# A change to a kernel

A Trainium2 kernel in Tile. Each change is traced through the code before it is run; then its result is given, and at the end why.

## The inputs

From the reference program:

~~~python
kernel_name = 'mk_cond_seq_d1_seqx_r2_3b6518'
_drawn_inputs = setup_inputs
def setup_inputs(seed: int=0):
    np.random.seed(seed)
    _w = jnp.asarray
    def _rec_inputs():
        import jax
        import jax.numpy as jnp
        _rk = jax.random.key(seed)
        x = -0.000125 + 0.9999 * jax.random.normal(jax.random.fold_in(_rk, 1), (4, 1024, 1024), jnp.float32)
        _lenS = 1024 - jax.random.randint(jax.random.fold_in(_rk, 7), (4,), 0, max(1, 1024 // 4) + 1, jnp.int32)
        _lenS2 = 1024 - jax.random.randint(jax.random.fold_in(_rk, 8), (4,), 0, max(1, 1024 // 4) + 1, jnp.int32)
        cond_2048 = 0.00782532 + 1.00527 * jax.random.normal(jax.random.fold_in(_rk, 11), (4, 1024), jnp.float32)
        return (x, cond_2048)
    x, cond_2048 = _rec_inputs()
    def _L0_cond_setup():
        import jax, jax.numpy as jnp
        import numpy as np
        B, T, LATENT, FFN, TEMB = (4, 2048, 128, 512, 1024)
        D = 8 * LATENT
        LN_EPS = 1e-05
        def _layernorm(h, g, b):
            mu = jnp.mean(h, axis=-1, keepdims=True)
            var = jnp.mean(jnp.square(h - mu), axis=-1, keepdims=True)
            return (h - mu) * jax.lax.rsqrt(var + LN_EPS) * g + b
        key = jax.random.key(seed)
        ks = jax.random.split(key, 12)
        s1 = 1.0 / np.sqrt(LATENT)
        s2 = 1.0 / np.sqrt(FFN)
        sd = 1.0 / np.sqrt(D)
        st = 1.0 / np.sqrt(TEMB)
        return {'x': jax.random.normal(ks[0], (B, T, D), dtype=jnp.float32), 'emb': jax.random.normal(ks[1], (B, TEMB), dtype=jnp.float32), 'W1': jax.random.uniform(ks[2], (8, LATENT, FFN), jnp.float32, -s1, s1), 'b1': jax.random.uniform(ks[3], (8, FFN), jnp.float32, -s1, s1), 'W2': jax.random.uniform(ks[4], (8, FFN, LATENT), jnp.float32, -s2, s2), 'b2': jax.random.uniform(ks[5], (8, LATENT), jnp.float32, -s2, s2), 'emb_W': jax.random.uniform(ks[6], (TEMB, 2 * D), jnp.float32, -st, st), 'emb_b': jax.random.uniform(ks[7], (2 * D,), jnp.float32, -st, st), 'ln_g': jnp.ones((D,), jnp.float32), 'ln_b': jnp.zeros((D,), jnp.float32), 'out_W': jax.random.uniform(ks[8], (D, D), jnp.float32, -sd, sd), 'out_b': jax.random.uniform(ks[9], (D,), jnp.float32, -sd, sd)}
    _L0_cond_all = _L0_cond_setup()
    _L0_cond_in = {k: v for k, v in _L0_cond_all.items() if k in ('W1', 'b1', 'W2', 'b2', 'emb_W', 'emb_b', 'ln_g', 'ln_b', 'out_W', 'out_b')}
    del _L0_cond_all
    return {'x': x, 'cond_2048': cond_2048, 'L0_cond_W1': _L0_cond_in['W1'], 'L0_cond_b1': _L0_cond_in['b1'], 'L0_cond_W2': _L0_cond_in['W2'], 'L0_cond_b2': _L0_cond_in['b2'], 'L0_cond_emb_W': _L0_cond_in['emb_W'], 'L0_cond_emb_b': _L0_cond_in['emb_b'], 'L0_cond_ln_g': _L0_cond_in['ln_g'], 'L0_cond_ln_b': _L0_cond_in['ln_b'], 'L0_cond_out_W': _L0_cond_in['out_W'], 'L0_cond_out_b': _L0_cond_in['out_b']}
def setup_inputs(seed=0):
    import zlib
    import numpy as np
    out = dict(_drawn_inputs(seed))
    spreads = {'L0_cond_ln_g': (1.0, 0.2), 'L0_cond_ln_b': (0.0, 0.1)}
    factors = {'L0_cond_emb_b': 6.371, 'L0_cond_out_b': 3.407}
    for name, (base, spread) in spreads.items():
        noise = np.random.default_rng([zlib.crc32(name.encode()), seed]).standard_normal(out[name].shape)
        drawn = base * np.exp(spread * noise) if base else spread * noise
        out[name] = jnp.asarray(drawn.astype(out[name].dtype))
    for name, factor in factors.items():
        out[name] = (out[name] * factor).astype(out[name].dtype)
    return out
~~~

## The kernel

This version passes the check below.

~~~python
from contextlib import ExitStack
import numpy as np
import concourse.bass as bass
import concourse.tile as tile
from concourse import mybir
from concourse._compat import with_exitstack
from concourse.masks import make_identity
F32 = mybir.dt.float32
FR = mybir.dt.float32r
AF = mybir.ActivationFunctionType
ALU = mybir.AluOpType
P = 128
T = 512
NT = 8
NE = 8
NF = 4
LAG = 3
C_B1, C_B2, C_G, C_LB, C_EB, C_OB, C_CO, C_END = 0, 32, 40, 48, 56, 72, 80, 112
@with_exitstack
def fused_kernel(ctx: ExitStack, tc: tile.TileContext, xT, w12, embw, outw, prm, out):
    nc = tc.nc
    PS = bass.MemoryType.PSUM
    wp = ctx.enter_context(tc.tile_pool(name="wp", bufs=1))
    sb = ctx.enter_context(tc.tile_pool(name="sb", bufs=2))
    p1 = ctx.enter_context(tc.tile_pool(name="p1", bufs=3, space=PS))
    p2 = ctx.enter_context(tc.tile_pool(name="p2", bufs=2, space=PS))
    po = ctx.enter_context(tc.tile_pool(name="po", bufs=2, space=PS))
    pq = ctx.enter_context(tc.tile_pool(name="pq", bufs=1, space=PS))
    par = wp.tile([P, C_END], F32, name="par")
    nc.sync.dma_start(out=par, in_=prm)
    eps = wp.tile([P, 1], F32, name="eps")
    nc.vector.memset(eps, 1e-5)
    onef = wp.tile([P, P], F32, name="onef")
    nc.vector.memset(onef, 1.0 / 1024.0)
    ones = wp.tile([P, P], FR, name="ones")
    nc.vector.tensor_copy(ones, onef)
    w1h, w1l, w2h, w2l = [], [], [], []
    owh, owl = [], []
    def split(hi, lo, src, eng_hi, eng_lo):
        if eng_hi is nc.scalar:
            nc.scalar.copy(hi, src)
        else:
            eng_hi.tensor_copy(hi, src)
        eng_lo.tensor_tensor(lo, src, hi.bitcast(F32), ALU.subtract)
    def load_w(e):
        for i, (hs, ls, nm) in enumerate(((w1h, w1l, "w1"), (w2h, w2l, "w2"))):
            raw = sb.tile([P, 512], F32, tag="hi", bufs=8, name=f"raw_{nm}_{e}")
            nc.sync.dma_start(out=raw, in_=w12[e, :, i * 512 : (i + 1) * 512])
            h = wp.tile([P, 512], FR, tag=f"{nm}h{e}", name=f"{nm}h_{e}")
            l = wp.tile([P, 512], FR, tag=f"{nm}l{e}", name=f"{nm}l_{e}")
            split(h, l, raw, nc.vector, nc.vector if e == 0 else nc.gpsimd)
            hs.append(h)
            ls.append(l)
    def load_ow(n):
        h = wp.tile([P, 1024], FR, tag="ow", bufs=16, name=f"owh_{n}")
        l = wp.tile([P, 1024], FR, tag="ow", bufs=16, name=f"owl_{n}")
        for i in range(2):
            raw = sb.tile([P, 512], F32, tag="hi", bufs=8, name=f"raw_ow_{n}_{i}")
            nc.sync.dma_start(out=raw, in_=outw[n, :, i * 512 : (i + 1) * 512])
            c = slice(i * 512, (i + 1) * 512)
            split(h[:, c], l[:, c], raw, nc.vector, nc.gpsimd)
        owh.append(h)
        owl.append(l)
    xcs = {}
    xq = {}
    def load_x(i):
        t, e = divmod(i, NE)
        xc = sb.tile([P, T], F32, tag="xc", bufs=2, name=f"xc_{i}")
        nc.sync.dma_start(out=xc, in_=xT[t, e])
        xcs[i] = xc
    def split_x(i):
        xc = xcs.pop(i)
        xh = sb.tile([P, T], FR, tag="xh", bufs=2, name=f"xh_{i}")
        xl = sb.tile([P, T], FR, tag="xl", bufs=2, name=f"xl_{i}")
        split(xh, xl, xc, nc.scalar, nc.vector)
        xq[i] = (xh, xl)
    def prefetch(i):
        if i + 2 < NT * NE:
            load_x(i + 2)
        if i + 1 < NT * NE:
            split_x(i + 1)
    sc = wp.tile([P, 8, 4], F32, name="sc")
    emb_ps = {}
    def emb_begin():
        nc.scalar.activation(sc.rearrange("p a b -> p (a b)"), par[:, C_CO:C_END], AF.Silu)
        emb_ps[0] = pq.tile([P, 512], F32, tag="q", name="emb_ps")
    def emb_step(kc):
        ps = emb_ps[0]
        ews = []
        for hf in range(2):
            ew = wp.tile([P, 1024], F32, tag="ow", bufs=16, name=f"ew_{kc}_{hf}")
            nc.sync.dma_start(out=ew, in_=embw[kc, :, hf * 1024 : (hf + 1) * 1024])
            ews.append(ew)
        for j in range(4):
            nc.tensor.matmul(
                ps[32 * j : 32 * j + 4, :],
                sc[:, kc, :],
                ews[j // 2][:, (j % 2) * 512 : (j % 2) * 512 + 512],
                start=(kc == 0),
                stop=(kc == 7),
                tile_position=(0, 32 * j),
                skip_group_check=True,
            )
    AB = wp.tile([P, 2, 8, 4], F32, name="AB")
    def emb_end():
        ident = sb.tile([P, P], F32, tag="g", name="ident")
        make_identity(nc, ident)
        eo = sb.tile([P, 512], F32, tag="g", name="eo")
        nc.vector.memset(eo, 0.0)
        ps = emb_ps.pop(0)
        for j in range(4):
            nc.vector.tensor_copy(eo[32 * j : 32 * j + 4, :], ps[32 * j : 32 * j + 4, :])
        tp = pq.tile([P, 512], F32, tag="q", name="emb_tp")
        for c in range(4):
            nc.tensor.transpose(tp[:, c * 128 : (c + 1) * 128], eo[:, c * 128 : (c + 1) * 128], ident)
        ss = sb.tile([P, 2, 8, 4], F32, tag="ss", bufs=1, name="ss")
        for k in range(2):
            for j in range(2):
                jj = 2 * k + j
                src = tp.rearrange("p (c q) -> p c q", c=4)[:, :, 32 * jj : 32 * jj + 4]
                nc.vector.tensor_tensor(
                    ss[:, k, 4 * j : 4 * j + 4, :],
                    src,
                    par[:, C_EB + 8 * k + 4 * j : C_EB + 8 * k + 4 * j + 4].unsqueeze(2).to_broadcast([P, 4, 4]),
                    ALU.add,
                )
        s1 = sb.tile([P, 8, 4], F32, tag="s1", bufs=1, name="s1")
        nc.vector.tensor_scalar(s1, ss[:, 0], 1.0, None, ALU.add)
        nc.vector.tensor_tensor(
            AB[:, 0], s1, par[:, C_G : C_G + 8].unsqueeze(2).to_broadcast([P, 8, 4]), ALU.mult
        )
        tmp = sb.tile([P, 8, 4], F32, tag="s2", bufs=1, name="tmpab")
        nc.vector.tensor_tensor(
            tmp, s1, par[:, C_LB : C_LB + 8].unsqueeze(2).to_broadcast([P, 8, 4]), ALU.mult
        )
        nc.vector.tensor_tensor(AB[:, 1], tmp, ss[:, 1], ALU.add)
    ys = {}
    accs = {}
    def ffn(t, hook):
        y = []
        ys[t] = y
        q = []
        cur = {}
        def second(e, fc, hh, hl):
            if fc == 0:
                cur["ps"] = p2.tile([P, T], F32, tag="f2", name=f"f2_{t}_{e}")
            ps = cur["ps"]
            c = slice(fc * P, (fc + 1) * P)
            nc.tensor.matmul(ps, w2h[e][:, c], hh, start=(fc == 0), stop=False)
            nc.tensor.matmul(ps, w2l[e][:, c], hh, start=False, stop=False)
            nc.tensor.matmul(ps, w2h[e][:, c], hl, start=False, stop=(fc == NF - 1))
            if fc == NF - 1:
                y.append(sb.tile([P, T], F32, tag="y", bufs=18, name=f"y_{t}_{e}"))
                nc.scalar.activation(y[e], ps, AF.Identity, bias=par[:, C_B2 + e : C_B2 + e + 1])
                if e == 1:
                    a = sb.tile([P, T], F32, tag="acc", bufs=1, name=f"acc_{t}")
                    accs[t] = a
                    nc.gpsimd.tensor_tensor(a, y[0], y[1], ALU.add)
                elif e > 1:
                    eng = nc.gpsimd if e < NE - 1 else nc.vector
                    eng.tensor_tensor(accs[t], accs[t], y[e], ALU.add)
        for e in range(NE):
            i = t * NE + e
            prefetch(i)
            xh, xl = xq.pop(i)
            for fc in range(NF):
                ps = p1.tile([P, T], F32, tag="f1", name=f"f1_{i}_{fc}")
                c = slice(fc * P, (fc + 1) * P)
                nc.tensor.matmul(ps, w1h[e][:, c], xh, start=True, stop=False)
                nc.tensor.matmul(ps, w1l[e][:, c], xh, start=False, stop=False)
                nc.tensor.matmul(ps, w1h[e][:, c], xl, start=False, stop=True)
                g = sb.tile([P, T], F32, tag="g", name=f"g_{i}_{fc}")
                nc.scalar.activation(g, ps, AF.Gelu, bias=par[:, C_B1 + e * NF + fc : C_B1 + e * NF + fc + 1])
                hh = sb.tile([P, T], FR, tag="hh", bufs=4, name=f"hh_{i}_{fc}")
                hl = sb.tile([P, T], FR, tag="hl", bufs=4, name=f"hl_{i}_{fc}")
                split(hh, hl, g, nc.scalar if fc % 4 == 3 else nc.vector, nc.vector)
                q.append((e, fc, hh, hl))
                if len(q) > LAG:
                    second(*q.pop(0))
            hook(e)
        while q:
            second(*q.pop(0))
    his = {}
    def split_s(t, d):
        s = ys[t][d]
        h = sb.tile([P, T], FR, tag="hi", bufs=8, name=f"hi_{t}_{d}")
        lo = sb.tile([P, T], FR, tag="y", bufs=18, name=f"lo_{t}_{d}")
        split(h, lo, s, nc.vector, nc.vector)
        his[(t, d)] = (h, lo)
    def stat(t, src, nm):
        sh = sb.tile([P, T], FR, tag="hh", bufs=4, name=f"sh_{nm}_{t}")
        sl = sb.tile([P, T], FR, tag="hl", bufs=4, name=f"sl_{nm}_{t}")
        split(sh, sl, src, nc.vector, nc.vector)
        ps = pq.tile([P, T], F32, tag="q", name=f"q_{nm}_{t}")
        nc.tensor.matmul(ps, ones, sh, start=True, stop=False)
        nc.tensor.matmul(ps, ones, sl, start=False, stop=True)
        return ps
    def ln_a(t):
        y = ys[t]
        mu = stat(t, accs.pop(t), "m")
        acc = sb.tile([P, T], F32, tag="acc", bufs=1, name=f"accv_{t}")
        accs[t] = acc
        for e in range(NE):
            nc.vector.tensor_tensor(y[e], y[e], mu, ALU.subtract)
            if e == 0:
                nc.scalar.activation(acc, y[e], AF.Square)
            else:
                sq = sb.tile([P, T], F32, tag="g", name=f"sq_{t}_{e}")
                nc.scalar.activation(sq, y[e], AF.Square)
                nc.vector.tensor_tensor(acc, acc, sq, ALU.add)
    def ln_b(t):
        y = ys[t]
        b = t // 2
        var = stat(t, accs.pop(t), "v")
        sd = sb.tile([P, T], F32, tag="g", name=f"sd_{t}")
        nc.scalar.activation(sd, var, AF.Sqrt, bias=eps)
        r = sb.tile([P, T], F32, tag="acc", bufs=1, name=f"r_{t}")
        nc.vector.reciprocal(r, sd)
        for e in range(NE):
            nc.vector.tensor_tensor(y[e], y[e], r, ALU.mult)
            nc.scalar.activation(
                y[e],
                y[e],
                AF.Silu,
                bias=AB[:, 1, e, b : b + 1],
                scale=AB[:, 0, e, b : b + 1],
            )
    def out_blk(t, n):
        xr = sb.tile([P, T], F32, tag="xr", bufs=3, name=f"xr_{t}_{n}")
        nc.sync.dma_start(out=xr, in_=xT[t, n])
        ps = po.tile([P, T], F32, tag="o", name=f"o_{t}_{n}")
        for d in range(NE):
            c = slice(d * P, (d + 1) * P)
            hi, lo = his[(t, d)]
            nc.tensor.matmul(ps, owh[n][:, c], hi, start=(d == 0), stop=False)
            nc.tensor.matmul(ps, owl[n][:, c], hi, start=False, stop=False)
            nc.tensor.matmul(ps, owh[n][:, c], lo, start=False, stop=(d == NE - 1))
        nc.vector.scalar_tensor_tensor(
            xr, ps, par[:, C_OB + n : C_OB + n + 1], xr, ALU.add, ALU.add
        )
        nc.sync.dma_start(out=out[t, n], in_=xr)
    load_x(0)
    load_w(0)
    load_x(1)
    split_x(0)
    emb_begin()
    def hook0(e):
        if e + 1 < NE:
            load_w(e + 1)
        emb_step(e)
    def hook1(e):
        if e == 0:
            emb_end()
            ln_a(0)
        if e == 1:
            ln_b(0)
        load_ow(e)
        if e == NE - 1:
            for d in range(NE):
                split_s(0, d)
    for t in range(NT):
        if t == 0:
            ffn(0, hook0)
            continue
        if t == 1:
            ffn(1, hook1)
        else:
            ffn(t, lambda e: split_s(t - 1, e))
        out_blk(t - 1, 0)
        ln_a(t)
        for n in (1, 2, 3):
            out_blk(t - 1, n)
        ln_b(t)
        for n in (4, 5, 6, 7):
            out_blk(t - 1, n)
    for d in range(NE):
        split_s(NT - 1, d)
    for n in range(NE):
        out_blk(NT - 1, n)
def kernel(**inputs):
    import concourse.bacc as bacc
    from concourse.bass_utils import run_bass_kernel_spmd
    a = {k: np.asarray(v) for k, v in inputs.items()}
    x = a["x"].reshape(NT, T, NE, P)
    xT = np.ascontiguousarray(x.transpose(0, 2, 3, 1))
    w1 = a["L0_cond_W1"]
    w2 = a["L0_cond_W2"].reshape(NE, NF, P, P).transpose(0, 2, 1, 3).reshape(NE, P, 512)
    w12 = np.ascontiguousarray(np.concatenate([w1, w2], axis=2))
    embw = np.ascontiguousarray(a["L0_cond_emb_W"].reshape(8, P, 2048))
    outw = np.ascontiguousarray(
        a["L0_cond_out_W"].reshape(NE, P, NE, P).transpose(2, 1, 0, 3).reshape(NE, P, 1024)
    )
    col = lambda v: np.asarray(v).reshape(-1, P).T
    prm = np.ascontiguousarray(
        np.concatenate(
            [
                col(a["L0_cond_b1"]),
                col(a["L0_cond_b2"]),
                col(a["L0_cond_ln_g"]),
                col(a["L0_cond_ln_b"]),
                col(a["L0_cond_emb_b"]),
                col(a["L0_cond_out_b"]),
                a["cond_2048"].reshape(4, 8, P).transpose(2, 1, 0).reshape(P, 32),
            ],
            axis=1,
        )
    )
    arrays = {"xT": xT, "w12": w12, "embw": embw, "outw": outw, "prm": prm}
    nc = bacc.Bacc("TRN2", target_bir_lowering=False, num_devices=1, dynamic_dma_scratch_size=512)
    args = [
        nc.dram_tensor(k, v.shape, mybir.dt.from_np(v.dtype), kind="ExternalInput").ap() for k, v in arrays.items()
    ]
    o = nc.dram_tensor("out_0_dram", (NT, NE, P, T), F32, kind="ExternalOutput").ap()
    with tile.TileContext(nc) as tc:
        fused_kernel(tc, *args, o)
    r = run_bass_kernel_spmd(nc, [arrays], core_ids=[0])
    got = np.asarray(r.results[0]["out_0_dram"])
    return np.ascontiguousarray(got.transpose(0, 3, 1, 2).reshape(4, 1024, 1024))
~~~

## The check

Each version is built for the chip and then run in the instruction-level simulator with its race detector on. The run must end, and the outputs must be finite and agree with the reference within bounds. A version can fail by a data race, a semaphore race, a deadlock, NaN or inf, wrong values, a read of memory that it has not written, or a refusal by the build. The simulator fills memory that was never written with NaN and refuses most reads of bytes that still belong to an earlier tile. Tile gives a tile its slot at its first write; tiles of one tag take their slots in the order in which the code first writes them, while other ready work may be reordered; a deadlock over slots is found when the kernel is built.

## Change 1, to the kernel above

~~~diff
--- before.py
+++ after.py
@@ -27,13 +27,15 @@
     po = ctx.enter_context(tc.tile_pool(name="po", bufs=2, space=PS))
     pq = ctx.enter_context(tc.tile_pool(name="pq", bufs=1, space=PS))
     par = wp.tile([P, C_END], F32, name="par")
-    nc.sync.dma_start(out=par, in_=prm)
     eps = wp.tile([P, 1], F32, name="eps")
     nc.vector.memset(eps, 1e-5)
     onef = wp.tile([P, P], F32, name="onef")
     nc.vector.memset(onef, 1.0 / 1024.0)
     ones = wp.tile([P, P], FR, name="ones")
     nc.vector.tensor_copy(ones, onef)
+    HH_ACT = (3,)
+    SHI_ENG = nc.vector
+    ACC_ENG = lambda e: nc.gpsimd if e < NE - 1 else nc.vector
     w1h, w1l, w2h, w2l = [], [], [], []
     owh, owl = [], []
     def split(hi, lo, src, eng_hi, eng_lo):
@@ -102,15 +104,18 @@
                 skip_group_check=True,
             )
     AB = wp.tile([P, 2, 8, 4], F32, name="AB")
-    def emb_end():
-        ident = sb.tile([P, P], F32, tag="g", name="ident")
+    def emb_out():
+        ident = sb.tile([P, P], F32, tag="xr", bufs=3, name="ident")
         make_identity(nc, ident)
-        eo = sb.tile([P, 512], F32, tag="g", name="eo")
+        eo = sb.tile([P, 512], F32, tag="xr", bufs=3, name="eo")
         nc.vector.memset(eo, 0.0)
         ps = emb_ps.pop(0)
         for j in range(4):
             nc.vector.tensor_copy(eo[32 * j : 32 * j + 4, :], ps[32 * j : 32 * j + 4, :])
-        tp = pq.tile([P, 512], F32, tag="q", name="emb_tp")
+        emb_ps[1] = (ident, eo)
+    def emb_tr():
+        ident, eo = emb_ps.pop(1)
+        tp = po.tile([P, 512], F32, tag="o", name="emb_tp")
         for c in range(4):
             nc.tensor.transpose(tp[:, c * 128 : (c + 1) * 128], eo[:, c * 128 : (c + 1) * 128], ident)
         ss = sb.tile([P, 2, 8, 4], F32, tag="ss", bufs=1, name="ss")
@@ -136,96 +141,90 @@
         nc.vector.tensor_tensor(AB[:, 1], tmp, ss[:, 1], ALU.add)
     ys = {}
     accs = {}
-    def ffn(t, hook):
-        y = []
-        ys[t] = y
-        q = []
-        cur = {}
-        def second(e, fc, hh, hl):
-            if fc == 0:
-                cur["ps"] = p2.tile([P, T], F32, tag="f2", name=f"f2_{t}_{e}")
-            ps = cur["ps"]
-            c = slice(fc * P, (fc + 1) * P)
-            nc.tensor.matmul(ps, w2h[e][:, c], hh, start=(fc == 0), stop=False)
-            nc.tensor.matmul(ps, w2l[e][:, c], hh, start=False, stop=False)
-            nc.tensor.matmul(ps, w2h[e][:, c], hl, start=False, stop=(fc == NF - 1))
-            if fc == NF - 1:
-                y.append(sb.tile([P, T], F32, tag="y", bufs=18, name=f"y_{t}_{e}"))
-                nc.scalar.activation(y[e], ps, AF.Identity, bias=par[:, C_B2 + e : C_B2 + e + 1])
-                if e == 1:
-                    a = sb.tile([P, T], F32, tag="acc", bufs=1, name=f"acc_{t}")
-                    accs[t] = a
-                    nc.gpsimd.tensor_tensor(a, y[0], y[1], ALU.add)
-                elif e > 1:
-                    eng = nc.gpsimd if e < NE - 1 else nc.vector
-                    eng.tensor_tensor(accs[t], accs[t], y[e], ALU.add)
-        for e in range(NE):
-            i = t * NE + e
-            prefetch(i)
-            xh, xl = xq.pop(i)
-            for fc in range(NF):
-                ps = p1.tile([P, T], F32, tag="f1", name=f"f1_{i}_{fc}")
-                c = slice(fc * P, (fc + 1) * P)
-                nc.tensor.matmul(ps, w1h[e][:, c], xh, start=True, stop=False)
-                nc.tensor.matmul(ps, w1l[e][:, c], xh, start=False, stop=False)
-                nc.tensor.matmul(ps, w1h[e][:, c], xl, start=False, stop=True)
-                g = sb.tile([P, T], F32, tag="g", name=f"g_{i}_{fc}")
-                nc.scalar.activation(g, ps, AF.Gelu, bias=par[:, C_B1 + e * NF + fc : C_B1 + e * NF + fc + 1])
-                hh = sb.tile([P, T], FR, tag="hh", bufs=4, name=f"hh_{i}_{fc}")
-                hl = sb.tile([P, T], FR, tag="hl", bufs=4, name=f"hl_{i}_{fc}")
-                split(hh, hl, g, nc.scalar if fc % 4 == 3 else nc.vector, nc.vector)
-                q.append((e, fc, hh, hl))
-                if len(q) > LAG:
-                    second(*q.pop(0))
-            hook(e)
-        while q:
-            second(*q.pop(0))
     his = {}
+    fq = {}
+    def f1(t, i):
+        e, fc = divmod(i, NF)
+        k = t * NE + e
+        if fc == 0:
+            prefetch(k)
+        xh, xl = xq[k] if fc < NF - 1 else xq.pop(k)
+        ps = p1.tile([P, T], F32, tag="f1", name=f"f1_{t}_{i}")
+        c = slice(fc * P, (fc + 1) * P)
+        nc.tensor.matmul(ps, w1h[e][:, c], xh, start=True, stop=False)
+        nc.tensor.matmul(ps, w1l[e][:, c], xh, start=False, stop=False)
+        nc.tensor.matmul(ps, w1h[e][:, c], xl, start=False, stop=True)
+        g = sb.tile([P, T], F32, tag="g", name=f"g_{t}_{i}")
+        nc.scalar.activation(g, ps, AF.Gelu, bias=par[:, C_B1 + i : C_B1 + i + 1])
+        hh = sb.tile([P, T], FR, tag="hh", bufs=4, name=f"hh_{t}_{i}")
+        hl = sb.tile([P, T], FR, tag="hl", bufs=4, name=f"hl_{t}_{i}")
+        split(hh, hl, g, nc.scalar if fc in HH_ACT else nc.vector, nc.vector)
+        fq[(t, i)] = (hh, hl)
+    f2ps = {}
+    def f2(t, i):
+        e, fc = divmod(i, NF)
+        hh, hl = fq.pop((t, i))
+        if fc == 0:
+            f2ps[t] = p2.tile([P, T], F32, tag="f2", name=f"f2_{t}_{e}")
+        ps = f2ps[t]
+        c = slice(fc * P, (fc + 1) * P)
+        nc.tensor.matmul(ps, w2h[e][:, c], hh, start=(fc == 0), stop=False)
+        nc.tensor.matmul(ps, w2l[e][:, c], hh, start=False, stop=False)
+        nc.tensor.matmul(ps, w2h[e][:, c], hl, start=False, stop=(fc == NF - 1))
+        if fc == NF - 1:
+            y = sb.tile([P, T], F32, tag="y", bufs=18, name=f"y_{t}_{e}")
+            ys[(t, e)] = y
+            nc.scalar.activation(y, ps, AF.Identity, bias=par[:, C_B2 + e : C_B2 + e + 1])
+            if e == 1:
+                accs[t] = sb.tile([P, T], F32, tag="acc", bufs=1, name=f"acc_{t}")
+                ACC_ENG(e).tensor_tensor(accs[t], ys[(t, 0)], y, ALU.add)
+            elif e > 1:
+                ACC_ENG(e).tensor_tensor(accs[t], accs[t], y, ALU.add)
     def split_s(t, d):
-        s = ys[t][d]
+        s = ys[(t, d)]
         h = sb.tile([P, T], FR, tag="hi", bufs=8, name=f"hi_{t}_{d}")
         lo = sb.tile([P, T], FR, tag="y", bufs=18, name=f"lo_{t}_{d}")
-        split(h, lo, s, nc.vector, nc.vector)
+        split(h, lo, s, nc.vector if t == 0 else SHI_ENG, nc.vector)
         his[(t, d)] = (h, lo)
-    def stat(t, src, nm):
+    def stat_split(t, nm):
+        src = accs.pop(t)
         sh = sb.tile([P, T], FR, tag="hh", bufs=4, name=f"sh_{nm}_{t}")
         sl = sb.tile([P, T], FR, tag="hl", bufs=4, name=f"sl_{nm}_{t}")
         split(sh, sl, src, nc.vector, nc.vector)
+        return sh, sl
+    def stat_mm(t, nm, hl):
         ps = pq.tile([P, T], F32, tag="q", name=f"q_{nm}_{t}")
-        nc.tensor.matmul(ps, ones, sh, start=True, stop=False)
-        nc.tensor.matmul(ps, ones, sl, start=False, stop=True)
+        nc.tensor.matmul(ps, ones, hl[0], start=True, stop=False)
+        nc.tensor.matmul(ps, ones, hl[1], start=False, stop=True)
         return ps
-    def ln_a(t):
-        y = ys[t]
-        mu = stat(t, accs.pop(t), "m")
-        acc = sb.tile([P, T], F32, tag="acc", bufs=1, name=f"accv_{t}")
-        accs[t] = acc
-        for e in range(NE):
-            nc.vector.tensor_tensor(y[e], y[e], mu, ALU.subtract)
-            if e == 0:
-                nc.scalar.activation(acc, y[e], AF.Square)
-            else:
-                sq = sb.tile([P, T], F32, tag="g", name=f"sq_{t}_{e}")
-                nc.scalar.activation(sq, y[e], AF.Square)
-                nc.vector.tensor_tensor(acc, acc, sq, ALU.add)
-    def ln_b(t):
-        y = ys[t]
-        b = t // 2
-        var = stat(t, accs.pop(t), "v")
+    def acc_tag(t):
+        return dict(tag="xr", bufs=3) if t == 0 else dict(tag="acc", bufs=1)
+    def ln_center(t, mu, e):
+        y = ys[(t, e)]
+        if e == 0:
+            accs[t] = sb.tile([P, T], F32, name=f"accv_{t}", **acc_tag(t))
+        acc = accs[t]
+        nc.vector.tensor_tensor(y, y, mu, ALU.subtract)
+        if e == 0:
+            nc.scalar.activation(acc, y, AF.Square)
+        else:
+            sq = sb.tile([P, T], F32, tag="g", name=f"sq_{t}_{e}")
+            nc.scalar.activation(sq, y, AF.Square)
+            nc.vector.tensor_tensor(acc, acc, sq, ALU.add)
+    def ln_rstd(t, var):
         sd = sb.tile([P, T], F32, tag="g", name=f"sd_{t}")
         nc.scalar.activation(sd, var, AF.Sqrt, bias=eps)
-        r = sb.tile([P, T], F32, tag="acc", bufs=1, name=f"r_{t}")
+        r = sb.tile([P, T], F32, name=f"r_{t}", **acc_tag(t))
         nc.vector.reciprocal(r, sd)
-        for e in range(NE):
-            nc.vector.tensor_tensor(y[e], y[e], r, ALU.mult)
-            nc.scalar.activation(
-                y[e],
-                y[e],
-                AF.Silu,
-                bias=AB[:, 1, e, b : b + 1],
-                scale=AB[:, 0, e, b : b + 1],
-            )
-    def out_blk(t, n):
+        return r
+    def ln_norm(t, r, e):
+        y = ys[(t, e)]
+        nc.vector.tensor_tensor(y, y, r, ALU.mult)
+    def ln_silu(t, e):
+        y = ys[(t, e)]
+        b = t // 2
+        nc.scalar.activation(y, y, AF.Silu, bias=AB[:, 1, e, b : b + 1], scale=AB[:, 0, e, b : b + 1])
+    def out_blk(t, n, cb):
         xr = sb.tile([P, T], F32, tag="xr", bufs=3, name=f"xr_{t}_{n}")
         nc.sync.dma_start(out=xr, in_=xT[t, n])
         ps = po.tile([P, T], F32, tag="o", name=f"o_{t}_{n}")
@@ -235,48 +234,90 @@
             nc.tensor.matmul(ps, owh[n][:, c], hi, start=(d == 0), stop=False)
             nc.tensor.matmul(ps, owl[n][:, c], hi, start=False, stop=False)
             nc.tensor.matmul(ps, owh[n][:, c], lo, start=False, stop=(d == NE - 1))
-        nc.vector.scalar_tensor_tensor(
-            xr, ps, par[:, C_OB + n : C_OB + n + 1], xr, ALU.add, ALU.add
-        )
-        nc.sync.dma_start(out=out[t, n], in_=xr)
+            if d == NE - 1:
+                nc.vector.scalar_tensor_tensor(
+                    xr, ps, par[:, C_OB + n : C_OB + n + 1], xr, ALU.add, ALU.add
+                )
+                nc.sync.dma_start(out=out[t, n], in_=xr)
+            cb(n, d)
     load_x(0)
     load_w(0)
+    nc.sync.dma_start(out=par, in_=prm)
     load_x(1)
     split_x(0)
     emb_begin()
-    def hook0(e):
-        if e + 1 < NE:
+    NI = NE * NF
+    for i in range(NI):
+        e, fc = divmod(i, NF)
+        if fc == 0 and e + 1 < NE:
             load_w(e + 1)
-        emb_step(e)
-    def hook1(e):
-        if e == 0:
-            emb_end()
-            ln_a(0)
-        if e == 1:
-            ln_b(0)
-        load_ow(e)
-        if e == NE - 1:
-            for d in range(NE):
-                split_s(0, d)
-    for t in range(NT):
-        if t == 0:
-            ffn(0, hook0)
-            continue
-        if t == 1:
-            ffn(1, hook1)
+        f1(0, i)
+        if i >= LAG:
+            f2(0, i - LAG)
+        if fc == 2:
+            emb_step(e)
+    st = {}
+    for i in range(NI):
+        e, fc = divmod(i, NF)
+        f1(1, i)
+        if i < LAG:
+            f2(0, NI - LAG + i)
         else:
-            ffn(t, lambda e: split_s(t - 1, e))
-        out_blk(t - 1, 0)
-        ln_a(t)
-        for n in (1, 2, 3):
-            out_blk(t - 1, n)
-        ln_b(t)
-        for n in (4, 5, 6, 7):
-            out_blk(t - 1, n)
+            f2(1, i - LAG)
+        if i == 1:
+            emb_out()
+        if i == 3:
+            st["m"] = stat_split(0, "m")
+        if i == 5:
+            emb_tr()
+            st["mu"] = stat_mm(0, "m", st["m"])
+        if fc == 0:
+            load_ow(e)
+        if 6 <= i < 14:
+            ln_center(0, st["mu"], i - 6)
+        if i == 14:
+            st["v"] = stat_split(0, "v")
+        if i == 16:
+            st["r"] = ln_rstd(0, stat_mm(0, "v", st["v"]))
+        if 20 <= i < 28:
+            ln_norm(0, st["r"], i - 20)
+    for d in range(NE):
+        ln_silu(0, d)
+        split_s(0, d)
+    for t in range(2, NT + 1):
+        st = {}
+        def cb(n, d):
+            j = n * NE + d
+            if t > NT:
+                return
+            if j in (1, 3, 5):
+                f2(t - 1, NI - LAG + j // 2)
+            if j == 5:
+                st["m"] = stat_split(t - 1, "m")
+            if j == 11:
+                st["mu"] = stat_mm(t - 1, "m", st["m"])
+                for e in range(NE):
+                    ln_center(t - 1, st["mu"], e)
+                st["v"] = stat_split(t - 1, "v")
+            if j == 32:
+                st["r"] = ln_rstd(t - 1, stat_mm(t - 1, "v", st["v"]))
+                for e in range(NE):
+                    ln_norm(t - 1, st["r"], e)
+                    ln_silu(t - 1, e)
+            if j >= 57 and j % 2 == 1 and j < 63 and t < NT:
+                f1(t, (j - 57) // 2)
+        for n in range(NE):
+            out_blk(t - 2, n, cb)
+        if t < NT:
+            for i in range(LAG, NI):
+                f1(t, i)
+                f2(t, i - LAG)
+                if i % 4 == 3:
+                    split_s(t - 1, i // 4)
     for d in range(NE):
         split_s(NT - 1, d)
     for n in range(NE):
-        out_blk(NT - 1, n)
+        out_blk(NT - 1, n, lambda n, d: None)
 def kernel(**inputs):
     import concourse.bacc as bacc
     from concourse.bass_utils import run_bass_kernel_spmd
~~~

### Trace

1. The hunks, in order.
- The `prm` load moves from the top to after `load_w(0)`. New constants are `HH_ACT`, `SHI_ENG` and `ACC_ENG`.
- `emb_end` becomes `emb_out` plus `emb_tr`. `ident` and `eo` move from tag `g` to `xr` (3 slots), and `emb_tp` moves from `pq`/`q` to `po`/`o` (2 banks).
- `ffn` becomes `f1(t, i)` and `f2(t, i)`, with `fq`, `f2ps`, and `ys` keyed by (t, e). Tags are `f1`, `g`, `hh`, `hl`, `f2`, `y`, `acc`.
- `stat` becomes `stat_split` and `stat_mm`. `ln_a`/`ln_b` become `ln_center`, `ln_rstd`, `ln_norm`, `ln_silu`. For t=0, `accv_0` and `r_0` use `xr`.
- `out_blk` gains a callback `cb(n, d)` after each d.
- The main loops are rewritten: batch 0, batch 1, then t=2..8 with out blocks of t-2 carrying the statistics of t-1 and the start of f1 of t.

2. Is `par` read before its DMA is recorded? The first reader is `emb_begin()` (`par[:, C_CO:C_END]`), after `nc.sync.dma_start(out=par, in_=prm)`. `load_x`, `load_w` and `split_x(0)` do not touch it. Closed.

3. Space. `ident` [128,128], `eo`, `accv_0` and `r_0` are at most 2 KiB per partition, the size `xr` already has. No tag gains bufs. PSUM stays 3+2+2+1 = 8 banks, one each.

4. Indices in batch 0. At i=0: `load_w(1)`, then `f1(0,0)` runs `prefetch(0)`: load_x(2), split_x(1). `xq[0]` exists from `split_x(0)`. At fc=3 `xq.pop(k)` drops it. At i=3 `f2(0,0)` opens `f2_0_0`. At i=31, `f2(0,28)` opens `f2_0_7`; 29, 30, 31 stay in `fq`. `w1h[e]` comes from `load_w(e)` at the start of e-1. The bias `C_B1 + i` equals the old `C_B1 + e * NF + fc`. `emb_step(e)` at fc=2 runs for e=0..7, filling 16 `ow` slots with `ew`. The last x prefetches are limited by `i + 2 < NT * NE` and `i + 1 < NT * NE`.

5. Batch 1, first trips. i=0: f1(1,0), f2(0,29). i=1: f1(1,1), f2(0,30), `emb_out`. i=2: f2(0,31) writes `y_0_7` and the final `acc_0` add. i=3: f1(1,3), f2(1,0), `stat_split(0,"m")`, which reads the complete `acc_0`. All eight emb steps precede `emb_out`, so `ps` is complete.

6. Does the extra `hh` tile deadlock? After i=3 the live tiles are hh_1_1, hh_1_2, hh_1_3 and sh_m: four of four. `hh_1_4` is coded before `f2(1,1)`. It waits for a release; the release of hh_1_1 needs the matmuls of f2(1,1), which need only hh_1_1, hl_1_1 and the already open bank `f2_1_0`. Nothing in f2(1,1) depends on hh_1_4, and ready work may be reordered ahead of the blocked copy. Likewise hh_1_5 takes hh_1_2's slot, hh_1_6 takes hh_1_3's, and hh_1_7 takes sh_m's, released by `stat_mm` at i=5. No cycle.

7. Does that `stat_mm` wait on something later? Tag `q` has one bank, held by `emb_ps` until the four copies into `eo`. `eo` is the second `xr` tile, so its slot is free. `emb_tr` takes an `o` bank with no earlier holder. Then `q_m_0` is written. The four transposes cover the bank's 512 columns with nothing accumulating, and `eo` is zeroed before its partial copies, so no NaN arises.

8. Centring, i=6..13. `ln_center(0, mu, 0)` creates `accv_0`, the third `xr` tile. `y_0_e` for e=0..7 all exist. Meanwhile `acc_1` is first written in f2(1,7) at i=10 under `acc` (one slot); `acc_0` was last read at i=3. Would the old tag have collided? `accv_0` is in `xr`, so the two can live together. `accs` is keyed by t: 0 holds accv_0, 1 holds acc_1.

9. i=14: `stat_split(0,"v")` pops accv_0. Live hh: 12, 13, 14 and sh_v. `hh_1_15` waits for f2(1,12), which opens `f2_1_3` in the bank of `f2_1_1`, already freed by its Identity activation. i=16: `q_v_0` reuses the `q` bank after the last mu read at i=13. `r_0` is the fourth `xr` tile; ident and eo are released by `emb_tr`. i=20..27 multiply each y_0_e by r_0 once.

10. Can tag `g` (2 slots) close a ring with `hh`? sq_0_e comes after g_1_(6+e); that g is released once its hh/hl split runs, which needs an earlier f2 or stat_mm. None of these reads an sq later in code order, so every wait points backwards or at independent matmuls.

11. `ow` and `hi` in batch 1. owh_0 and owl_0 wait for `ew` tiles whose matmuls are in batch 0. `load_ow(e)` runs at fc=0 for all eight e, so raw tiles precede hi_0_0. hi_0_0..7 then need the 8 `hi` slots, freed by the raw splits.

12. `y` count. After batch 1: y_0 eight, y_1_0..6 seven, 15. `split_s(0,d)` adds lo_0_d and then frees y_0_d: peak 16. End: lo_0 eight plus y_1 seven. `AB` was written at i=5, before `ln_silu(0,d)`, and the silu precedes the split for each d.

13. t=2. j=1,3,5 give f2(1,29), (1,30), (1,31): `NI - LAG + j // 2` is 29, 30, 31. `f2ps[1]` is still `f2_1_7`, opened by f2(1,28). y_1_7 makes 16 of 18. The open out group sits in an `o` bank and f2 in its own; by the Trainium skill's page "PSUM — Partial Sum Buffer", a first matmul clears bits only in its own 2 KiB bank, so the interleaving leaves both sums intact.

14. At j=5 `stat_split(1,"m")` follows the last acc add. At j=11 `accv_1` takes `acc` after acc_1's reads; all eight centrings run, then the v split. At j=32 the `q` bank is free of mu reads; r_1 takes `acc` after accv_1; each y is normalised and then activated. j=57,59,61 give f1(2,0), f1(2,1), f1(2,2), three hh tiles after sh_v was released at 32. Then i=3..31 runs f1 and f2(i-3), with split_s(1,0) at i=3 and split_s(1,7) at i=31, so each d is split once.

15. Are hi_0/lo_0 overwritten too early? hi_1_0 is coded after out_blk(0,7), the last reader, and waits for its release. The `y` tag then holds y_1 eight, plus lo_1 and y_2 growing while y_1 shrinks: at most 16. acc_2 at f2(2,7) follows the last read of r_1.

16. Last trip, t=8: out_blk(6), f2(7,29..31) and the statistics of 7; f1 is barred by `t < NT`. The tail splits and stores batch 7. out_blk covers 0..6 in the loop and 7 after. `his` for 6 is written at t=7. `cb` reads `t` and `st` within the same trip, so late binding is harmless.

17. Operands. The subtract of `ln_center`, `ln_norm` and the reciprocal run on the vector engine, the accumulate adds on GpSimd read SBUF only (`accs[t]`, `y`), and `scalar_tensor_tensor` has one PSUM tensor input. `emb_tr` adds tp (PSUM) to par (SBUF). The Trainium skill's PSUM page allows one PSUM tensor input per vector instruction and none for GpSimd; both hold.

18. Weighing. No wait was found that points to work depending on it, no read precedes its writer, and each stage runs once per (t, e). The riskiest new access is sh_m as a fourth live `hh` tile while hh_1_4 is pending; `f2(1, i - LAG)`, reading hh_1_1 and hl_1_1 and writing an open bank, frees the slot. A pass is expected, with a small residue for slot scheduling.

Verdict before the run: it passes the check (chance of passing: 90 in 100).

### Result

The version passed the check.

## Why change 1 passed

A near version deadlocked:

~~~text
DeadlockException: Deadlock detected!
Tile xr_0_3_1578 (needed by I-1579, InstDMACopy from kernel.py::227) is waiting for a slot of tag 'xr' of pool 'sb' (bufs=3); all of that tag's slots are held by xr_0_0_1437, xr_0_1_1482, xr_0_2_1549.
Tile r_0_1128 (needed by I-1129, InstReciprocal from kernel.py::216) is waiting for a slot of tag 'acc' of pool 'sb' (bufs=1); all of that tag's slots are held by acc_1_986.
Tile xh_18_1802 (needed by I-1804, InstTensorCopy from kernel.py::43) is waiting for a slot of tag 'xh' of pool 'sb' (bufs=2); all of that tag's slots are held by xh_16_1327, xh_17_1728.
[cut]
~~~

From that version to this one:

~~~diff
--- before.py
+++ after.py
@@ -198,8 +198,10 @@
         nc.tensor.matmul(ps, ones, hl[1], start=False, stop=True)
         return ps
+    def acc_tag(t):
+        return dict(tag="xr", bufs=3) if t == 0 else dict(tag="acc", bufs=1)
     def ln_center(t, mu, e):
         y = ys[(t, e)]
         if e == 0:
-            accs[t] = sb.tile([P, T], F32, tag="acc", bufs=1, name=f"accv_{t}")
+            accs[t] = sb.tile([P, T], F32, name=f"accv_{t}", **acc_tag(t))
         acc = accs[t]
         nc.vector.tensor_tensor(y, y, mu, ALU.subtract)
@@ -213,5 +215,5 @@
         sd = sb.tile([P, T], F32, tag="g", name=f"sd_{t}")
         nc.scalar.activation(sd, var, AF.Sqrt, bias=eps)
-        r = sb.tile([P, T], F32, tag="acc", bufs=1, name=f"r_{t}")
+        r = sb.tile([P, T], F32, name=f"r_{t}", **acc_tag(t))
         nc.vector.reciprocal(r, sd)
         return r
~~~

The riskiest place is `r_0`. Batch 0's statistics now run inside batch 1, and `acc_1` is first written at i=10 by `f2(1,7)`, before `ln_rstd` at i=16. In the near version both used `acc`, with one slot, and its message shows `r_0_1128` waiting on `acc_1_986`.

The code closes that wait into a ring, a derivation the cut message does not spell out. `acc_1` is freed by `stat_split(1,"m")`, after the last add, which reads `y_1_7`. `y_1_7` is coded at t=2 (j=5), after `lo_0_0` to `lo_0_7` of the same tag `y`. The check's rule that tiles of one tag are first written in code order makes it wait for them, and they need `ln_norm` with `r_0`. The waits of `xr_0_3` and `xh_18` are likely consequences.

`return dict(tag="xr", bufs=3) if t == 0` breaks the ring. The order in `xr` is `ident`, `eo`, `accv_0`, `r_0`, then `xr_0_0`. `ident` and `eo` end with `emb_tr` at i=5, so `r_0` depends on nothing later. For t of 1 and more, `acc` is safe: `r_t` is coded at j=32, before `acc_{t+1}` in `f2(t + 1, 7)`. The starting kernel was protected likewise: `ln_b(0)` ran in `hook1(1)`, before `acc_1`.

On a chip. No chip run of this version is shown, and a pass in the simulator leaves that open.

The trace in hindsight. The forecast was right, but the decisive risk was only half closed. Step 8 asks "Would the old tag have collided?" about `accv_0` and leaves it there; step 9 puts `r_0` in `xr` with its predecessors released, but never sets it against `acc_1`, which outlives batch 1.

Step 18 is false in "The riskiest new access is sh_m": the near run shows it was `r_0` against `acc_1`.

Step 6 is false in "hh_1_6 takes hh_1_3's" in code order: `stat_mm` at i=5 frees `sh_m` before `f2(1,3)` at i=6 frees `hh_1_3`. The no-ring result stands.

Step 10 rested on a general claim that "every wait points backwards"; the successful build settles that slot doubt.

To carry over. When a stage is moved later past another batch's first write in a one-slot tag, list that tag's first writes in the new code order, and check whether freeing each holder depends, also through other tags' order, on the tile that waits.
